# A change to a kernel

A Trainium2 kernel in Tile for eight cores. Each change is traced through the code before it is run; then its result is given, and at the end why.

## The reference

~~~python
import numpy as np
import jax
import jax.numpy as jnp
def _softmax(x, axis=-1):
    return jax.nn.softmax(x, axis=axis)
def _gelu(x):
    return jax.nn.gelu(x, approximate=True)
def _silu(x):
    return jax.nn.silu(x)
def _sigmoid(x):
    return jax.nn.sigmoid(x)
def _layernorm(x, axis=-1, eps=1e-05):
    m = jnp.mean(x, axis=axis, keepdims=True)
    v = jnp.var(x, axis=axis, keepdims=True)
    return (x - m) / jnp.sqrt(v + eps)
def _scatter_add(tgt, idx, src, axis=0):
    return tgt.at[idx].add(src)
def _segment_sum(src, seg, n):
    return jax.ops.segment_sum(src, seg, n)
kernel_name = 'mk_seq_postln_d1_jaxref_r8_8e675a'
def setup_float32(seed: int=0):
    np.random.seed(seed)
    _w = jnp.asarray
    def _L0_attn_setup():
        import jax, jax.numpy as jnp
        import numpy as np
        D_MODEL = 256
        N_HEADS = 16
        D_K = D_MODEL // N_HEADS
        EPS = 1e-06
        key = jax.random.key(0)
        ks = jax.random.split(key, 9)
        s = 1.0 / np.sqrt(D_MODEL)
        return {'x': jax.random.normal(ks[0], (4, 512, D_MODEL), dtype=jnp.float32), 'Wq': jax.random.normal(ks[1], (D_MODEL, D_MODEL), dtype=jnp.float32) * s, 'bq': jnp.zeros((D_MODEL,), dtype=jnp.float32), 'Wk': jax.random.normal(ks[2], (D_MODEL, D_MODEL), dtype=jnp.float32) * s, 'bk': jnp.zeros((D_MODEL,), dtype=jnp.float32), 'Wv': jax.random.normal(ks[3], (D_MODEL, D_MODEL), dtype=jnp.float32) * s, 'bv': jnp.zeros((D_MODEL,), dtype=jnp.float32), 'Wo': jax.random.normal(ks[4], (D_MODEL, D_MODEL), dtype=jnp.float32) * s, 'bo': jnp.zeros((D_MODEL,), dtype=jnp.float32)}
    _L0_attn_in = _L0_attn_setup()
    def _L0_ffn_setup():
        import jax, jax.numpy as jnp
        import numpy as np
        H = 256
        E = 8
        TOPK = 2
        I_MOE = 128
        I_SH = 512
        def _silu_and_mul(gu):
            g, u = jnp.split(gu, 2, axis=-1)
            return jax.nn.silu(g) * u
        key = jax.random.key(0)
        ks = jax.random.split(key, 6)
        s = lambda *sh: 1.0 / np.sqrt(sh[-2])
        hidden_states = jax.random.normal(ks[0], (2, 128, H), dtype=jnp.float32)
        w_gate = jax.random.normal(ks[1], (H, E), dtype=jnp.float32) * (1.0 / np.sqrt(H))
        w_gate_up = jax.random.normal(ks[2], (E, H, 2 * I_MOE), dtype=jnp.float32) * (1.0 / np.sqrt(H))
        w_down = jax.random.normal(ks[3], (E, I_MOE, H), dtype=jnp.float32) * (1.0 / np.sqrt(I_MOE))
        w_sh_gate_up = jax.random.normal(ks[4], (H, 2 * I_SH), dtype=jnp.float32) * (1.0 / np.sqrt(H))
        w_sh_down = jax.random.normal(ks[5], (I_SH, H), dtype=jnp.float32) * (1.0 / np.sqrt(I_SH))
        return {'hidden_states': hidden_states, 'w_gate': w_gate, 'w_gate_up': w_gate_up, 'w_down': w_down, 'w_sh_gate_up': w_sh_gate_up, 'w_sh_down': w_sh_down}
    _L0_ffn_in = _L0_ffn_setup()
    _d = {'L0_attn_x': _L0_attn_in['x'], 'L0_attn_Wq': _L0_attn_in['Wq'], 'L0_attn_bq': _L0_attn_in['bq'], 'L0_attn_Wk': _L0_attn_in['Wk'], 'L0_attn_bk': _L0_attn_in['bk'], 'L0_attn_Wv': _L0_attn_in['Wv'], 'L0_attn_bv': _L0_attn_in['bv'], 'L0_attn_Wo': _L0_attn_in['Wo'], 'L0_attn_bo': _L0_attn_in['bo'], 'L0_ffn_w_gate': _L0_ffn_in['w_gate'], 'L0_ffn_w_gate_up': _L0_ffn_in['w_gate_up'], 'L0_ffn_w_down': _L0_ffn_in['w_down'], 'L0_ffn_w_sh_gate_up': _L0_ffn_in['w_sh_gate_up'], 'L0_ffn_w_sh_down': _L0_ffn_in['w_sh_down']}
    _x0 = _d['L0_attn_x']
    _d['L0_attn_x'] = jax.random.normal(jax.random.fold_in(jax.random.key(0), 1), (4, 512, 256), dtype=_x0.dtype)
    del _x0
    return _d
def reference_float32(L0_attn_x, L0_attn_Wq, L0_attn_bq, L0_attn_Wk, L0_attn_bk, L0_attn_Wv, L0_attn_bv, L0_attn_Wo, L0_attn_bo, L0_ffn_w_gate, L0_ffn_w_gate_up, L0_ffn_w_down, L0_ffn_w_sh_gate_up, L0_ffn_w_sh_down):
    def _L0_attn_ref(x, Wq, bq, Wk, bk, Wv, bv, Wo, bo):
        import jax, jax.numpy as jnp
        import numpy as np
        D_MODEL = 256
        N_HEADS = 16
        D_K = D_MODEL // N_HEADS
        EPS = 1e-06
        b, n, _ = x.shape
        h, d = (N_HEADS, D_K)
        def proj(W, bias):
            y = jnp.einsum('bnm,dm->bnd', x, W) + bias
            return y.reshape(b, n, h, d).transpose(0, 2, 1, 3)
        Q = jax.nn.relu(proj(Wq, bq))
        K = jax.nn.relu(proj(Wk, bk))
        V = proj(Wv, bv)
        pos = jnp.arange(n, dtype=x.dtype)
        decay = jnp.exp(-pos / n)[None, None, :, None]
        Q = Q * decay
        K = K * decay
        KV = jnp.einsum('bhnd,bhne->bhde', K, V)
        Ksum = K.sum(axis=2)
        Z = 1.0 / (jnp.einsum('bhnd,bhd->bhn', Q, Ksum)[..., None] + EPS)
        out = jnp.einsum('bhnd,bhde->bhne', Q, KV) * Z
        out = out.transpose(0, 2, 1, 3).reshape(b, n, h * d)
        return jnp.einsum('bnm,dm->bnd', out, Wo) + bo
    def _L0_ffn_ref(hidden_states, w_gate, w_gate_up, w_down, w_sh_gate_up, w_sh_down):
        import jax, jax.numpy as jnp
        import numpy as np
        H = 256
        E = 8
        TOPK = 2
        I_MOE = 128
        I_SH = 512
        def _silu_and_mul(gu):
            g, u = jnp.split(gu, 2, axis=-1)
            return jax.nn.silu(g) * u
        orig_shape = hidden_states.shape
        x = hidden_states.reshape(-1, orig_shape[-1])
        router_logits = x @ w_gate
        probs = jax.nn.softmax(router_logits, axis=-1)
        topk_w, topk_ids = jax.lax.top_k(probs, TOPK)
        topk_w = topk_w / jnp.sum(topk_w, axis=-1, keepdims=True)
        combine = jnp.sum(topk_w[..., None] * jax.nn.one_hot(topk_ids, E, dtype=x.dtype), axis=1)
        gu = jnp.einsum('th,ehf->etf', x, w_gate_up)
        act = _silu_and_mul(gu)
        eo = jnp.einsum('eti,eih->eth', act, w_down)
        routed = jnp.einsum('te,eth->th', combine, eo)
        shared = _silu_and_mul(x @ w_sh_gate_up) @ w_sh_down
        return (routed + shared).reshape(orig_shape)
    x = L0_attn_x
    x = _layernorm(x + _L0_attn_ref(x, L0_attn_Wq, L0_attn_bq, L0_attn_Wk, L0_attn_bk, L0_attn_Wv, L0_attn_bv, L0_attn_Wo, L0_attn_bo), axis=-1)
    x = _layernorm(x + _L0_ffn_ref(x, L0_ffn_w_gate, L0_ffn_w_gate_up, L0_ffn_w_down, L0_ffn_w_sh_gate_up, L0_ffn_w_sh_down), axis=-1)
    return x
_drawn_inputs = setup_float32
def setup_float32(seed=0):
    import zlib
    import numpy as np
    out = dict(_drawn_inputs(seed))
    spreads = {'L0_attn_bq': (0.0, 0.339),
     'L0_attn_bk': (0.0, 0.394),
     'L0_attn_bv': (0.0, 0.1),
     'L0_attn_bo': (0.0, 0.1)}
    factors = {}
    for name, (base, spread) in spreads.items():
        noise = np.random.default_rng([zlib.crc32(name.encode()), seed]).standard_normal(out[name].shape)
        drawn = base * np.exp(spread * noise) if base else spread * noise
        out[name] = jnp.asarray(drawn.astype(out[name].dtype))
    for name, factor in factors.items():
        out[name] = (out[name] * factor).astype(out[name].dtype)
    return out
def setup_inputs():
    return {k: jnp.asarray(v).astype(jnp.bfloat16) for k, v in setup_float32(0).items()}
def reference(**inputs):
    out = reference_float32(**{k: v.astype(jnp.float32) for k, v in inputs.items()})
    return jax.tree.map(lambda v: v.astype(jnp.bfloat16), out)
~~~

## The kernel

This version passes the check below.

~~~python
import numpy as np
import ml_dtypes
import concourse.bass as bass
import concourse.tile as tile
from concourse import mybir
from concourse.libnrt import PhysicalAddress
from concourse.replica_groups import get_dma_mask_from_physical, logical_to_physical_core_id
BF = mybir.dt.bfloat16
F32 = mybir.dt.float32
ACT = mybir.ActivationFunctionType
ALU = mybir.AluOpType
ENG = mybir.EngineType
def input_shard_spec():
    return {"L0_attn_x": (("core_a", "core_b"), None, None)}
def _constants(nc):
    bf = ml_dtypes.bfloat16
    blk = np.kron(np.eye(8), np.ones((16, 16))).astype(np.float32)
    mask = np.concatenate([blk, blk[:, ::16]], axis=1).astype(bf)
    dec = np.exp(-np.arange(512, dtype=np.float64) / 512.0)
    deck = dec.reshape(4, 128).T.astype(np.float32).copy()
    e = (1e-6 / dec).astype(np.float32)
    hi = e.astype(bf)
    mid = (e - hi.astype(np.float32)).astype(bf)
    lo = (e - hi.astype(np.float32) - mid.astype(np.float32)).astype(bf)
    return (
        nc.inline_tensor(mask, "c_mask"),
        nc.inline_tensor(deck, "c_deck"),
        nc.inline_tensor(np.stack([hi, mid, lo]), "c_eps3"),
    )
def kernel(tc: tile.TileContext, ins: dict, outs: list) -> None:
    nc = tc.nc
    out_rows = outs[0][:].flatten_outer_dims().rearrange("(r t p) f -> t p r f", r=8, t=2)
    x = ins["L0_attn_x"][:].flatten_outer_dims()
    c_mask, c_deck, c_eps3 = _constants(nc)
    with (
        tc.sbuf_pool(name="sb", bufs=1) as sb,
        tc.sbuf_pool(name="wk", bufs=3) as wk,
        tc.sbuf_pool(name="wk4", bufs=5) as wk4,
        tc.psum_pool(name="ps", bufs=2) as ps,
    ):
        order = tc.manual_schedule(engines={ENG.PE, ENG.Activation, ENG.DVE, ENG.Pool, ENG.SP})
        order.__enter__()
        def bank(tag, shape, dt=F32):
            return ps.tile(shape, dt, name="p_" + tag, tag=tag)
        brow = sb.tile([128, 2, 256], BF, name="brow")
        nc.vector.memset(brow[:, 0], 0.0)
        z = sb.tile([128, 512], BF, name="z")
        nc.vector.memset(z[:], 0.0)
        scr = sb.tile([1, 8], F32, name="scr")
        nc.vector.memset(scr[:], 1.0)
        scr2 = sb.tile([1, 8], F32, name="scr2")
        ident = sb.tile([128, 128], BF, name="ident")
        nc.gpsimd.dma_start(out=brow[0:1, 0], in_=ins["L0_attn_bk"][:].unsqueeze(0))
        nc.gpsimd.memset(ident[:], 0.0)
        nc.gpsimd.affine_select(
            out=ident[:], in_=ident[:], compare_op=ALU.not_equal, fill=1.0, base=0,
            pattern=[[-1, 128]], channel_multiplier=1,
        )
        ones = sb.tile([128, 128], BF, name="ones")
        nc.vector.memset(ones[:], 1.0)
        mhalf = sb.tile([128, 1], F32, name="mhalf")
        nc.vector.memset(mhalf[:], -0.5)
        eps5 = sb.tile([128, 1], F32, name="eps5")
        nc.vector.memset(eps5[:], 1e-5)
        nc.vector.memset(brow[:, 1], 0.0)
        x_sb = sb.tile([128, 4, 256], BF, name="x_sb")
        xT = sb.tile([128, 2, 512], BF, name="xT")
        wT = [sb.tile([128, 2, 256], BF, name=f"wT{i}") for i in range(4)]
        wsrc = [ins["L0_attn_" + n][:] for n in ("Wk", "Wv", "Wq", "Wo")]
        wo = sb.tile([128, 2, 256], BF, name="wo")
        eps3 = sb.tile([128, 256], BF, name="eps3")
        nc.sync.dma_start_transpose(xT[:], x)
        for i in (0, 2, 1, 3):
            nc.sync.dma_start_transpose(wT[i][:], wsrc[i])
        nc.sync.dma_start(out=wo[:], in_=wsrc[3].rearrange("(b p) m -> p b m", p=128))
        own = nc.scalar.snap((nc.scalar.partition_id() % 2) * 256)
        nc.scalar.activation(scr2[:], scr[:], ACT.Sqrt)
        nc.scalar.copy(eps3[:], z[:, 0:256])
        xo = sb.tile([128, 2, 256], BF, name="xo")
        nc.scalar.dma_start(out=xo[:], in_=x[bass.ds(own, 256)].rearrange("(t p) f -> p t f", p=128))
        nc.scalar.dma_start(out=eps3[0:3], in_=c_eps3[:, bass.ds(own, 256)])
        deck = sb.tile([128, 4], F32, name="deck")
        nc.gpsimd.dma_start(out=deck[:], in_=c_deck[:])
        nc.gpsimd.dma_start(out=x_sb[:], in_=x.rearrange("(t p) f -> p t f", p=128))
        bqc = sb.tile([128, 2], F32, name="bqc")
        bqh = sb.tile([128, 2], BF, name="bqh")
        nc.gpsimd.dma_start(out=bqh[:], in_=ins["L0_attn_bq"][:].rearrange("(b p) -> p b", p=128))
        mask = sb.tile([128, 136], BF, name="mask")
        nc.gpsimd.dma_start(out=mask[:], in_=c_mask[:])
        bvb = sb.tile([128, 256], BF, name="bvb")
        nc.gpsimd.dma_start(out=bvb[:], in_=ins["L0_attn_bv"][:].unsqueeze(0).to_broadcast([128, 256]))
        wg = sb.tile([128, 2, 8], BF, name="wg")
        nc.gpsimd.dma_start(out=wg[:], in_=ins["L0_ffn_w_gate"][:].rearrange("(k p) e -> p k e", p=128))
        nc.gpsimd.dma_start(out=brow[0:1, 1], in_=ins["L0_attn_bo"][:].unsqueeze(0))
        boc = sb.tile([128, 2], BF, name="boc")
        nc.gpsimd.dma_start(out=boc[:], in_=ins["L0_attn_bo"][:].rearrange("(b p) -> p b", p=128))
        wsgu = sb.tile([128, 2, 1024], BF, name="wsgu")
        nc.sync.dma_start(out=wsgu[:], in_=ins["L0_ffn_w_sh_gate_up"][:].rearrange("(k p) f -> p k f", p=128))
        wgu = [sb.tile([128, 2, 2, 256], BF, name=f"wgu{i}") for i in range(4)]
        wd = [sb.tile([128, 4, 256], BF, name=f"wd{i}") for i in range(2)]
        wsd = sb.tile([128, 4, 256], BF, name="wsd")
        def load_gu(i):
            nc.sync.dma_start(
                out=wgu[i][:],
                in_=ins["L0_ffn_w_gate_up"][2 * i : 2 * i + 2].rearrange("e (k p) f -> p e k f", p=128),
            )
        load_gu(0)
        load_gu(1)
        nc.sync.dma_start(out=wsd[:], in_=ins["L0_ffn_w_sh_down"][:].rearrange("(c p) h -> p c h", p=128))
        load_gu(2)
        load_gu(3)
        for i in range(2):
            nc.sync.dma_start(out=wd[i][:], in_=ins["L0_ffn_w_down"][4 * i : 4 * i + 4].rearrange("e p h -> p e h"))
        junk = bank("c", [128, 512])
        def spin(n, cols=512):
            for _ in range(n):
                nc.tensor.matmul(junk[:, 0:cols], z[:, 0:128], z[:, 0:cols], start=True, stop=True)
        y = [sb.tile([128, 256], BF, name=f"y{t}") for t in range(2)]
        every = [sb.tile([128, 8, 256], BF, name=f"every{t}") for t in range(2)]
        coll = tc.collective(
            replica_groups=[list(range(8))], shared_outs=[every[0][:], every[1][:]], sems=2
        )
        cc = coll.__enter__()
        def gather(t):
            for arm in tc.SwitchCoreId([ENG.Pool, ENG.SP], n=256):
                rank = arm.logical % 8
                first = arm.logical - rank
                def phys(r):
                    return logical_to_physical_core_id(first + r, arm.node_id_4, trn_type="TRN2")
                def mask_from(r):
                    return get_dma_mask_from_physical(phys(r), phys(0))
                if rank == 0:
                    if t == 0:
                        cc.wait_entry_barrier(synchronizes=[every[0][:]])
                    inc = sum(bin(mask_from(r)).count("1") for r in range(1, 8))
                    nc.sync.dma_start(out=out_rows[t][:, 0], in_=y[t][:])
                    cc.wait_inc(cc.sems[t], inc, acquire=[every[t][:]])
                    nc.sync.dma_start(out=out_rows[t][:, 1:8], in_=every[t][:, 1:8])
                else:
                    to = PhysicalAddress.from_phys(phys(0))
                    cc.remote_dma(
                        every[t][:, rank],
                        y[t][:],
                        remote_sem=cc.sems[t],
                        pid=to.pnc,
                        routing_id=to.rid,
                        dma_engine_mask=mask_from(rank),
                    )
        def transposes(p, blocks, plain=False):
            for j, s in enumerate(blocks):
                if plain:
                    nc.tensor.matmul(p[:, j * 128 : (j + 1) * 128], s, ident[:], start=True, stop=True)
                else:
                    nc.tensor.transpose(p[:, j * 128 : (j + 1) * 128], s, ident[:])
        spin(6)
        kk = sb.tile([128, 4, 256], BF, name="kk")
        pk = [bank("acc" if t < 2 else "g", [128, 256]) for t in range(4)]
        def project_k(t):
            p = pk[t]
            for k in range(2):
                nc.tensor.matmul(p[:], xT[:, k, t * 128 : (t + 1) * 128], wT[0][:, k], start=False, stop=k == 1)
            if t != 1:
                nc.vector.tensor_scalar(kk[:, t], p[:], 0.0, deck[:, t : t + 1], ALU.max, ALU.mult)
            else:
                nc.scalar.activation(kk[:, t], p[:], ACT.Relu, scale=deck[:, t : t + 1])
        xoT = sb.tile([128, 2, 256], BF, name="xoT")
        qT = sb.tile([128, 2, 256], BF, name="qT")
        gT = sb.tile([128, 2, 256], BF, name="gT")
        for t in range(2):
            nc.tensor.matmul(pk[t][:], ones[:], brow[:, 0], start=True, stop=False)
        project_k(0)
        project_k(1)
        nc.tensor.matmul(pk[2][:], ones[:], brow[:, 0], start=True, stop=False)
        project_k(2)
        p = bank("u", [128, 512], BF)
        transposes(p, [xo[:, t, k * 128 : (k + 1) * 128] for k in range(2) for t in range(2)])
        nc.scalar.copy(xoT[:], p[:].rearrange("p (k n) -> p k n", k=2))
        nc.tensor.matmul(pk[3][:], ones[:], brow[:, 0], start=True, stop=False)
        project_k(3)
        nc.vector.tensor_copy(bqc[:], bqh[:])
        pg = [ps.tile([128, 256], F32, name=f"pg{m}", tag="acc") for m in range(2)]
        def x_k(t):
            for m in range(2):
                nc.tensor.matmul(
                    pg[m][:], x_sb[:, t, m * 128 : (m + 1) * 128], kk[:, t], start=t == 0, stop=t == 3
                )
        x_k(0)
        x_k(1)
        pq = []
        for b in range(2):
            p = bank("gu"[b], [128, 256])
            for k in range(2):
                nc.tensor.matmul(
                    p[:], wT[2][:, k, b * 128 : (b + 1) * 128], xoT[:, k], start=k == 0, stop=k == 1
                )
            pq.append(p)
        nc.scalar.activation(qT[:, 0], pq[0][:], ACT.Relu, bias=bqh[:, 0:1])
        nc.vector.tensor_scalar(qT[:, 1], pq[1][:], bqc[:, 1:2], 0.0, ALU.add, ALU.max)
        pc = bank("c", [128, 128])
        ksum = pc[:, 0:16].rearrange("p (b h) -> p b h", b=2)
        den = pc[:, 16:48].rearrange("p (t b h) -> p t b h", t=2, b=2)
        for b in range(2):
            for t in range(4):
                nc.tensor.matmul(
                    ksum[:, b], kk[:, t, b * 128 : (b + 1) * 128], ones[:, 0:8], start=t == 0, stop=t == 3
                )
        kz = sb.tile([128, 2, 8], BF, name="kz")
        nc.vector.tensor_mul(kz[:], ksum, mask[:, 128:136].unsqueeze(1).to_broadcast([128, 2, 8]))
        bvk = sb.tile([128, 2, 128], BF, name="bvk")
        nc.gpsimd.tensor_mul(
            bvk[:].rearrange("p b (h e) -> p (b h) e", h=8),
            bvb[:].rearrange("p (b h e) -> p (b h) e", b=2, h=8),
            kz[:].rearrange("p b h -> p (b h)").unsqueeze(2).to_broadcast([128, 16, 16]),
        )
        x_k(2)
        x_k(3)
        nc.vector.tensor_copy(gT[:, 0], pg[0][:])
        nc.scalar.copy(gT[:, 1], pg[1][:])
        kvm = sb.tile([128, 2, 128], BF, name="kvm")
        bank_o = [ps.tile([128, 512], F32, name=f"po{t}", tag="acc") for t in range(2)]
        po = [p[:, 0:256] for p in bank_o]
        wog = bank_o[1][:, 256:272].rearrange("p (b e) -> p b e", b=2)
        wgs = bank_o[1][:, 272:280]
        raw = [pc[:, 72 + 8 * t : 80 + 8 * t] for t in range(2)]
        wogs = sb.tile([128, 2, 2, 8], BF, name="wogs")
        wgc = sb.tile([128, 8], F32, name="wgc")
        def raw_logits(t):
            sl = slice(t * 128, (t + 1) * 128)
            ops = [(xoT[:, b, sl], wg[:, b]) for b in range(2)]
            ops += [(boc[:, b : b + 1].to_broadcast([128, 128]), wg[:, b]) for b in range(2)]
            ops += [(aT[t][:, b], wogs[:, i, b]) for b in range(2) for i in range(2)]
            for i, (l, r) in enumerate(ops):
                nc.tensor.matmul(raw[t], l, r, start=i == 0, stop=i == 7)
        for t in range(2):
            for b in range(2):
                nc.tensor.matmul(
                    den[:, t, b], qT[:, b, t * 128 : (t + 1) * 128], kz[:, b], start=True, stop=False
                )
                nc.tensor.matmul(
                    den[:, t, b], eps3[:, t * 128 : (t + 1) * 128], ones[:, 0:8], start=False, stop=True
                )
        pkv = bank("g", [128, 2, 128])
        for b in range(2):
            for m in range(2):
                nc.tensor.matmul(
                    pkv[:, b], gT[:, m, b * 128 : (b + 1) * 128], wT[1][:, m, b * 128 : (b + 1) * 128],
                    start=m == 0, stop=m == 1,
                )
        for m in range(2):
            for b in range(2):
                nc.tensor.matmul(
                    wog[:, m], wo[:, b, m * 128 : (m + 1) * 128], wg[:, b], start=b == 0, stop=b == 1
                )
        for b in range(2):
            nc.tensor.matmul(wgs, ones[:], wg[:, b], start=b == 0, stop=b == 1)
        rz = sb.tile([128, 32], F32, name="rz")
        rze = [sb.tile([128, 2, 128], BF, name=f"rze{t}") for t in range(2)]
        def expand(t):
            nc.vector.tensor_copy(
                rze[t][:].rearrange("p b (h e) -> p (b h) e", h=8),
                rz[:, t * 16 : (t + 1) * 16].unsqueeze(2).to_broadcast([128, 16, 16]),
            )
        nc.vector.reciprocal(rz[:], pc[:, 16:48])
        expand(0)
        nc.vector.tensor_mul(kvm[:], pkv[:], mask[:, 0:128].unsqueeze(1).to_broadcast([128, 2, 128]))
        expand(1)
        nc.vector.tensor_copy(wogs[:, 0], wog)
        nc.vector.tensor_scalar_mul(wgc[:], wgs, -1.0)
        nc.vector.tensor_sub(wogs[:, 1], wog, wogs[:, 0])
        zb = sb.tile([128, 2, 2, 128], BF, name="zb")
        pn = []
        def inverse(t):
            p = bank("g", [128, 2, 128])
            for b in range(2):
                nc.tensor.matmul(p[:, b], rze[t][:, b], ident[:], start=True, stop=True)
            nc.scalar.copy(zb[:, t], p[:])
        def numerators(t):
            p = bank("u", [128, 2, 128])
            for b in range(2):
                for i, w in enumerate((bvk, kvm)):
                    nc.tensor.matmul(
                        p[:, b], w[:, b], qT[:, b, t * 128 : (t + 1) * 128], start=i == 0, stop=i == 1
                    )
            pn.append(p)
        inverse(0)
        numerators(0)
        inverse(1)
        numerators(1)
        for t in range(2):
            nc.tensor.matmul(po[t], ones[:], brow[:, 1], start=True, stop=False)
            nc.tensor.matmul(po[t], ident[:], xo[:, t], start=False, stop=False)
        aT = [wk.tile([128, 2, 128], BF, name="aT") for t in range(2)]
        for t in range(2):
            nc.vector.tensor_mul(aT[t][:], pn[t][:], zb[:, t])
        def project_out(t):
            for b in range(2):
                nc.tensor.matmul(po[t], aT[t][:, b], wT[3][:, b], start=False, stop=b == 1)
        project_out(0)
        raw_logits(0)
        project_out(1)
        raw_logits(1)
        spin(2)
        comb = [sb.tile([128, 8], BF, name=f"comb{t}") for t in range(2)]
        cb = [sb.tile([128, 8, 128], BF, name=f"cb{t}") for t in range(2)]
        bounce = [tc.dram_tile([8, 128], BF, name=f"bounce{t}") for t in range(2)]
        def router(t, mv, rs):
            l = wk.tile([128, 8], F32, name="l")
            nc.vector.scalar_tensor_tensor(l[:], wgc[:], mv[:, 0:1], raw[t], ALU.mult, ALU.add)
            yield
            mx = wk.tile([128, 8], F32, name="mx")
            nc.vector.max(mx[:], l[:])
            yield
            nb = wk.tile([128, 1], F32, name="nb")
            nc.vector.tensor_scalar(nb[:], mx[:, 0:1], mx[:, 1:2], -0.5, ALU.add, ALU.mult)
            yield
            nbr = wk.tile([128, 1], F32, name="nbr")
            nc.vector.tensor_mul(nbr[:], nb[:], rs[:])
            th = wk.tile([128, 8], F32, name="th")
            nc.scalar.activation(th[:], l[:], ACT.Tanh, bias=nbr[:], scale=rs[:])
            yield
            nc.vector.tensor_scalar(th[:], th[:], 0.5, 0.5, ALU.mult, ALU.add)
            yield
            nc.vector.scalar_tensor_tensor(comb[t][:], l[:], mx[:, 1:2], th[:], ALU.is_ge, ALU.mult)
            nc.sync.dma_start(out=bounce[t][:].rearrange("e n -> n e"), in_=comb[t][:])
            yield
        def spread(t):
            nc.sync.dma_start(out=cb[t][:], in_=bounce[t][:].unsqueeze(0).to_broadcast([128, 8, 128]))
        x1 = [sb.tile([128, 256], BF, name=f"x1_{t}") for t in range(2)]
        def ln_stats(src):
            st = wk.tile([128, 6], F32, name="st")
            nc.vector.bn_stats(st[:], src)
            mv = wk.tile([128, 2], F32, name="mv")
            nc.vector.bn_aggr(mv[:], st[:])
            return mv
        def rstd_act(mv):
            sd = wk.tile([128, 1], F32, name="sd")
            nc.scalar.activation(sd[:], mv[:, 1:2], ACT.Sqrt, bias=eps5[:])
            rs = wk.tile([128, 1], F32, name="rs")
            nc.vector.reciprocal(rs[:], sd[:])
            return rs
        def rstd_pool(mv):
            rs = wk.tile([128, 1], F32, name="rs")
            nc.gpsimd.tensor_scalar_add(rs[:], mv[:, 1:2], 1e-5)
            nc.gpsimd.tensor_tensor(rs[:], rs[:], mhalf[:], ALU.pow)
            return rs
        def ln_apply(dst, src, mv, rs):
            nc.vector.tensor_scalar(dst, src, mv[:, 0:1], rs[:], ALU.subtract, ALU.mult)
        mv = ln_stats(po[0])
        sd = wk.tile([128, 1], F32, name="sd")
        nc.scalar.activation(sd[:], mv[:, 1:2], ACT.Sqrt, bias=eps5[:])
        nc.scalar.activation(scr2[:], scr[:], ACT.Silu)
        zc = sb.tile([128, 256], BF, name="zc")
        nc.vector.tensor_scalar(zc[:], po[0], mv[:, 0:1], None, ALU.subtract)
        rs = wk.tile([128, 1], F32, name="rs")
        nc.vector.reciprocal(rs[:], sd[:])
        r0 = router(0, mv, rs)
        next(r0)
        diag = sb.tile([128, 128], BF, name="diag")
        nc.vector.tensor_scalar_mul(diag[:], ident[:], rs[:])
        x1T = [sb.tile([128, 2, 128], BF, name=f"x1T{t}") for t in range(2)]
        pa = [None, None]
        def x1_transpose(t):
            p = bank("uc"[t], [128, 256], F32 if t == 0 else BF)
            if t == 0:
                for k in range(2):
                    nc.tensor.matmul(
                        p[:, k * 128 : (k + 1) * 128], zc[:, k * 128 : (k + 1) * 128], diag[:], start=True, stop=True
                    )
            else:
                transposes(p, [x1[t][:, k * 128 : (k + 1) * 128] for k in range(2)])
            nc.vector.tensor_copy(x1T[t][:], p[:].rearrange("p (k n) -> p k n", k=2))
        def weight(q, j, off, k):
            if q == 0:
                return wsgu[:, k, off * 512 + j * 128 : off * 512 + (j + 1) * 128]
            e = 4 * (q - 1) + j
            return wgu[e // 2][:, e % 2, k, off * 128 : (off + 1) * 128]
        def gates(t, q, off, js=range(4), tag=None):
            p = bank(tag or "gu"[off], [128, 4, 128])
            for j in js:
                for k in range(2):
                    nc.tensor.matmul(p[:, j], weight(q, j, off, k), x1T[t][:, k], start=k == 0, stop=k == 1)
            return p
        def gate_up(t, q):
            return gates(t, q, 0), gates(t, q, 1)
        def silu(pg):
            sg = wk.tile([128, 4, 128], BF, name="sg")
            nc.scalar.activation(sg[:], pg[:], ACT.Silu)
            return sg
        def times(pu, sg):
            act = wk4.tile([128, 4, 128], BF, name="act")
            nc.vector.tensor_mul(act[:], pu[:], sg[:])
            return act
        def weighted(act, t, q):
            wa = wk.tile([128, 4, 128], BF, name="wa")
            nc.vector.tensor_mul(wa[:], act[:], cb[t][:, 4 * (q - 1) : 4 * q])
            return wa
        def activate_half(pg, pu, i):
            sg = wk.tile([128, 2, 128], BF, name="sgh")
            nc.scalar.activation(sg[:], pg[:, 2 * i : 2 * i + 2], ACT.Silu)
            act = wk.tile([128, 2, 128], BF, name="acth")
            nc.vector.tensor_mul(act[:], pu[:, 2 * i : 2 * i + 2], sg[:])
            return act
        def down(t, q, act, last=False):
            for j in range(4):
                w = wsd[:, j] if q == 0 else wd[q - 1][:, j]
                nc.tensor.matmul(
                    pa[t][:], act[:, j], w, start=False, stop=last and j == 3, skip_group_check=True
                )
        def residual(t):
            pa[t] = ps.tile([128, 256], F32, name=f"pa{t}", tag="acc")
            a, b = (diag, zc) if t == 0 else (ident, x1[1])
            nc.tensor.matmul(pa[t][:], a[:], b[:], start=True, stop=False, skip_group_check=True)
        spin(2)
        next(r0)
        st = wk.tile([128, 6], F32, name="st")
        nc.vector.bn_stats(st[:], po[1])
        next(r0)
        x1_transpose(0)
        next(r0)
        mv1 = wk.tile([128, 2], F32, name="mv")
        nc.vector.bn_aggr(mv1[:], st[:])
        rs1 = rstd_pool(mv1)
        r1 = router(1, mv1, rs1)
        next(r1)
        g = gates(0, 0, 0)
        next(r0)
        next(r1)
        next(r0)
        next(r1)
        sg = silu(g)
        u = gates(0, 0, 1)
        residual(0)
        next(r1)
        g = gates(0, 1, 0)
        a00 = times(u, sg)
        next(r1)
        next(r1)
        sg = silu(g)
        ln_apply(x1[1][:], po[1], mv1, rs1)
        spread(0)
        spread(1)
        u = gates(0, 1, 1)
        a01 = times(u, sg)
        g = gates(0, 2, 0)
        x1_transpose(1)
        u = gates(0, 2, 1)
        a02 = times(u, silu(g))
        down(0, 0, a00)
        residual(1)
        g, u = gate_up(1, 1)
        a11 = times(u, silu(g))
        w01 = weighted(a01, 0, 1)
        w02 = weighted(a02, 0, 2)
        g, u = gate_up(1, 2)
        a12 = times(u, silu(g))
        g = gates(1, 0, 0)
        sg = silu(g)
        down(0, 1, w01)
        down(0, 2, w02, last=True)
        u = gates(1, 0, 1)
        nc.scalar.activation(scr2[:], scr[:], ACT.Sqrt)
        w11 = weighted(a11, 1, 1)
        w12 = weighted(a12, 1, 2)
        down(1, 1, w11)
        down(1, 2, w12)
        mv = ln_stats(pa[0][:])
        a10 = times(u, sg)
        rs = rstd_act(mv)
        ln_apply(y[0][:], pa[0][:], mv, rs)
        gather(0)
        down(1, 0, a10, last=True)
        mv = ln_stats(pa[1][:])
        rs = rstd_act(mv)
        ln_apply(y[1][:], pa[1][:], mv, rs)
        gather(1)
        coll.__exit__(None, None, None)
        order.__exit__(None, None, None)
~~~

## The check

Each version is built for the chip and then run in the instruction-level simulator with its race detector on. The run must end, and the outputs must be finite and agree with the reference within bounds. A version can fail by a data race, a semaphore race, a deadlock, NaN or inf, wrong values, a read of memory that it has not written, or a refusal by the build. The simulator fills memory that was never written with NaN and refuses most reads of bytes that still belong to an earlier tile. Tile gives a tile its slot at its first write; tiles of one tag take their slots in the order in which the code first writes them, while other ready work may be reordered; a deadlock over slots is found when the kernel is built.

## Change 1, to the kernel above

~~~diff
--- before.py
+++ after.py
@@ -159,7 +159,7 @@
             p = pk[t]
             for k in range(2):
                 nc.tensor.matmul(p[:], xT[:, k, t * 128 : (t + 1) * 128], wT[0][:, k], start=False, stop=k == 1)
-            if t != 1:
+            if t % 3 == 0:
                 nc.vector.tensor_scalar(kk[:, t], p[:], 0.0, deck[:, t : t + 1], ALU.max, ALU.mult)
             else:
                 nc.scalar.activation(kk[:, t], p[:], ACT.Relu, scale=deck[:, t : t + 1])
@@ -170,11 +170,11 @@
             nc.tensor.matmul(pk[t][:], ones[:], brow[:, 0], start=True, stop=False)
         project_k(0)
         project_k(1)
+        p = bank("u", [128, 512], BF)
+        transposes(p, [xo[:, t, k * 128 : (k + 1) * 128] for k in range(2) for t in range(2)])
+        nc.vector.tensor_copy(xoT[:], p[:].rearrange("p (k n) -> p k n", k=2))
         nc.tensor.matmul(pk[2][:], ones[:], brow[:, 0], start=True, stop=False)
         project_k(2)
-        p = bank("u", [128, 512], BF)
-        transposes(p, [xo[:, t, k * 128 : (k + 1) * 128] for k in range(2) for t in range(2)])
-        nc.scalar.copy(xoT[:], p[:].rearrange("p (k n) -> p k n", k=2))
         nc.tensor.matmul(pk[3][:], ones[:], brow[:, 0], start=True, stop=False)
         project_k(3)
         nc.vector.tensor_copy(bqc[:], bqh[:])
@@ -184,8 +184,6 @@
                 nc.tensor.matmul(
                     pg[m][:], x_sb[:, t, m * 128 : (m + 1) * 128], kk[:, t], start=t == 0, stop=t == 3
                 )
-        x_k(0)
-        x_k(1)
         pq = []
         for b in range(2):
             p = bank("gu"[b], [128, 256])
@@ -196,9 +194,16 @@
             pq.append(p)
         nc.scalar.activation(qT[:, 0], pq[0][:], ACT.Relu, bias=bqh[:, 0:1])
         nc.vector.tensor_scalar(qT[:, 1], pq[1][:], bqc[:, 1:2], 0.0, ALU.add, ALU.max)
+        x_k(0)
+        x_k(1)
         pc = bank("c", [128, 128])
         ksum = pc[:, 0:16].rearrange("p (b h) -> p b h", b=2)
         den = pc[:, 16:48].rearrange("p (t b h) -> p t b h", t=2, b=2)
+        for t in range(2):
+            nc.tensor.matmul(
+                pc[:, 16 + 16 * t : 32 + 16 * t], eps3[:, t * 128 : (t + 1) * 128], ones[:, 0:16],
+                start=True, stop=False, skip_group_check=True,
+            )
         for b in range(2):
             for t in range(4):
                 nc.tensor.matmul(
@@ -234,10 +239,8 @@
         for t in range(2):
             for b in range(2):
                 nc.tensor.matmul(
-                    den[:, t, b], qT[:, b, t * 128 : (t + 1) * 128], kz[:, b], start=True, stop=False
-                )
-                nc.tensor.matmul(
-                    den[:, t, b], eps3[:, t * 128 : (t + 1) * 128], ones[:, 0:8], start=False, stop=True
+                    den[:, t, b], qT[:, b, t * 128 : (t + 1) * 128], kz[:, b], start=False, stop=True,
+                    skip_group_check=True,
                 )
         pkv = bank("g", [128, 2, 128])
         for b in range(2):
@@ -277,7 +280,7 @@
         def numerators(t):
             p = bank("u", [128, 2, 128])
             for b in range(2):
-                for i, w in enumerate((bvk, kvm)):
+                for i, w in enumerate((kvm, bvk)):
                     nc.tensor.matmul(
                         p[:, b], w[:, b], qT[:, b, t * 128 : (t + 1) * 128], start=i == 0, stop=i == 1
                     )
~~~

### Trace

1. Hunks in diff order.
   - (a) `project_k` evicts t=0,3 on the vector engine and t=1,2 on the scalar engine. It touches `kk`, `deck`, and the `acc` and `g` banks.
   - (b) The `xo` transposes (tag `u`) move before `pk[2]`'s bias matmul. Their eviction into `xoT` becomes `nc.vector.tensor_copy`.
   - (c) `x_k(0)` and `x_k(1)` move after the q projection and its evictions (tag `acc`, `pg`).
   - (d) Two eps matmuls now write `pc[:, 16:32]` and `pc[:, 32:48]` before the `ksum` matmuls (tag `c`).
   - (e) The `den` matmuls become `start=False, stop=True`, and the later eps matmuls are gone.
   - (f) `numerators` accumulates `kvm` before `bvk`.

2. Hunk (a). For t=0..3, `t % 3 == 0` gives vector, scalar, scalar, vector. Both forms compute max(p,0)·deck, since the decay in `deck` is positive and relu(scale·p) equals scale·relu(p). `kk[:, 2]` still has a writer before `x_k(2)`. Closed.

3. Hunk (b). Who writes `xo` before the transposes? `nc.scalar.dma_start(out=xo[:] ...)` was issued far earlier, and the tile dependency makes the PE wait for it. The blocks are j=0..3 = (k0,t0),(k0,t1),(k1,t0),(k1,t1). The view `"p (k n) -> p k n"` with k=2 therefore gives 256 token columns per k, as `xoT` needs. The output is 512 bf16 = 1024 bytes, within one 2 KiB bank. A bf16 read of PSUM by VectorE is legal. Each run has 128 elements and starts 4-byte aligned, so the paired two-byte writes of a PE transpose land in place. This bank holds no open accumulation.

4. Can the new order form a cycle? PE: pk0, pk1, transposes, pk2, pk3, q, x_k(0). Vector: kk0, xoT, kk3, bqc, qT1. Scalar: kk1, kk2, qT0. Each eviction needs only PE work placed before it.
   - Tag `g`: pk2, pk3, then `pq[0]`, which waits for the scalar read of pk2. That read depends only on `project_k(2)`.
   - Tag `u`: transpose tile, then `pq[1]` in the second slot. `numerators` comes later.
   - Tag `acc`: pk0, pk1, then pg0, pg1, which wait for the kk0 and kk1 reads. `po` waits for the gT copies, which follow `x_k(3)`.
   - No wait points forward.

5. Hunk (c). `pg[m]` for m=0,1 are two tiles and so two banks. `x_k(0)` has `start=True` in each, t=1 and 2 add, and t=3 stops. What lands between is q work before t=0, and eps and ksum work in `pc`'s bank. The bits of `pg`'s banks are untouched between trips.

6. Hunk (d), operands. `eps3[:, t*128:(t+1)*128]` is K=128 by M=128. Rows 0..2 come from the DMA and the rest are zero from `nc.scalar.copy(eps3[:], z[:, 0:256])`. `ones[:, 0:16]` is N=16. The outputs are columns 16..31 and 32..47, which are `den[:, 0]` and `den[:, 1]` with b and h flattened. Shapes agree. `pc` is now first written here. Its tag order stays junk, `pc`, then later `c` tiles, so the slot is sound.

7. Does the eps value survive to the `den` matmul? All of `pc` is one bank, and the output covers four quadrants.
   - eps t=0, `start=True`: clears all bits of the bank, sets columns 16..31.
   - eps t=1, `start=True`: clears again, sets 32..47. Columns 16..31 keep data with clear bits.
   - ksum b=0, t=0, `start=t == 0`: clears the whole bank, sets columns 0..7. t=1..3 accumulate there.
   - ksum b=1, t=0: clears again, sets 8..15. Group b=0 has already finished, so ksum itself is right.

   The Trainium skill's PSUM page says `first_mm` clears the bits of the whole 2 KiB bank on the quadrants touched. It adds that a matmul without it overwrites where the bit is clear.

8. Hunk (e). `den[:, t, b]`, `start=False`, is called for (0,0), (0,1), (1,0), (1,1). Each covers 8 columns whose bits are clear after step 7, so each overwrites. Final `pc[:, 16:48]` is q·Ksum with no eps. This defect is certain on every schedule. The bits are defined, the bytes are written, and no stale data is added.

9. Does losing eps reach the output? `nc.vector.reciprocal(rz[:], pc[:, 16:48])` takes 1/den. Ksum sums 512 relu keys with decays between 1 and 0.37, so each entry is on the order of 100. A row with any positive q has den far above 1e-6/dec, and the shift vanishes below bf16 precision.
   The exception is a head whose 16 q values are all zero after relu. Then den = 0, rz = inf, and `inverse` multiplies inf by ident's zeros, giving NaN for a whole feature row.
   q is close to a zero-mean normal of spread 1 with symmetric biases, so the chance per token and head averages 2^-16. There are 4·512·16 = 32768 pairs, hence about 0.5 expected and roughly a 0.4 chance of at least one. The drawn data cannot be computed here.

10. Could the group check object to the group structure? The eps matmuls have `stop=False` and `skip_group_check=True`. The ksum matmuls keep the check and start in the same bank. Whether a skipped group counts as open for a checked one is not shown. The Trainium skill says the hardware raises no error for it.

11. Ordering around `pc`. `kz` reads ksum on vector, and the `den` matmuls need `kz`, so they follow it. `reciprocal` reads after the last `den` write. `raw_logits` later clears bits only, and its columns 72..87 are disjoint from den. Removing the late eps matmuls removes no other wait, because `eps3` is now awaited earlier. No bank conflict appears.

12. Hunk (f). `kvm` is ready after its vector multiply, and `bvk` after its Pool multiply. Both precede use by tile dependency. The sum is the same in either order, and `start=i == 0` and `stop=i == 1` bracket each b. The b=0 group ends before b=1 starts in the shared bank.

13. Weighing. The only real fault is the lost eps of steps 7 and 8, which is certain but numerically invisible unless a token-head has all sixteen q at zero. Then NaN would come first. A refusal by the group check is a smaller possibility. The riskiest new access is `den` with `start=False`. It writes finite, near-exact sums because the last ksum `start=True` leaves its bits clear. The forecast leans to a pass, with NaN as the main alternative.

Verdict before the run: it passes the check (chance of passing: 57 in 100).

### Result

The version produced NaN or inf.

~~~text
concourse.bass_interp.WorkerFailure: Worker process crashed during simulation: 3 (exit code 1), 4 (exit code 1), 7 (exit code 1)
Worker 3 raised bass_rust.NonfiniteError: rz_280 has 16 nonfinite elements, 0.048828125%
(The other workers' errors are in this exception's `raised`, and on stderr.)
~~~

## Trying a fix

Steps 7 to 9 found it. Worker 3's message names `rz_280`, with 16 nonfinite elements (0.048828125%): the infinite reciprocals of step 9. The eps sums need their bits set when `den` accumulates, so they must follow the ksum starts and clear the bank only once.

~~~diff
--- before.py
+++ after.py
@@ -200,14 +200,14 @@
         ksum = pc[:, 0:16].rearrange("p (b h) -> p b h", b=2)
         den = pc[:, 16:48].rearrange("p (t b h) -> p t b h", t=2, b=2)
+        for b in range(2):
+            for t in range(4):
+                nc.tensor.matmul(
+                    ksum[:, b], kk[:, t, b * 128 : (b + 1) * 128], ones[:, 0:8], start=t == 0, stop=t == 3
+                )
         for t in range(2):
             nc.tensor.matmul(
                 pc[:, 16 + 16 * t : 32 + 16 * t], eps3[:, t * 128 : (t + 1) * 128], ones[:, 0:16],
-                start=True, stop=False, skip_group_check=True,
+                start=t == 0, stop=False, skip_group_check=True,
             )
-        for b in range(2):
-            for t in range(4):
-                nc.tensor.matmul(
-                    ksum[:, b], kk[:, t, b * 128 : (b + 1) * 128], ones[:, 0:8], start=t == 0, stop=t == 3
-                )
         kz = sb.tile([128, 2, 8], BF, name="kz")
         nc.vector.tensor_mul(kz[:], ksum, mask[:, 128:136].unsqueeze(1).to_broadcast([128, 2, 8]))
~~~

Both ksum groups end before the first eps matmul clears the bank; their data stays for `kz`. The second eps matmul has `start=False`, finds clear bits in columns 32..47, overwrites and sets them. No start follows before `den`, so all four `den` blocks add to eps and every reciprocal is finite. Tags and space are unchanged. The remaining risk is the group check or a second fault hidden by the early stop; both look small. Chance of passing: 90 in 100.

The patched version passed the check.

The run confirms that the reordered eps matmuls pass; the patched version was not run on a chip. The patch cures the fault, but eps no longer precedes ksum. "must follow the ksum starts" holds only while those starts are kept: by the written bits alone, eps could stay first if its second matmul and all ksum matmuls had `start=False`. "infinite reciprocals": the message fits one, read 16 times through `to_broadcast([128, 16, 16])` in `expand`, a view of 32768 elements.

## Why change 1 failed

The Trainium skill's PSUM page gives the deciding rule: on the quadrants it touches, a matmul with the flag clears the written bits of the whole bank and keeps the data, and a later matmul without it overwrites where the bit is clear. Before the change each eps matmul directly followed its own `den` group's start, so no other start came between the two terms of a sum.

On a chip the term is lost too, by bit behaviour measured on trn2, so zero denominators reach the reciprocal; this is harm and not only a checker's objection. The chip run itself is not run.

The trace in hindsight. Steps 7 and 8 reached the cause. The estimate in step 9 and the weighing in step 13 went wrong: "hence about 0.5 expected and roughly a 0.4 chance of at least one", then a forecast that "leans to a pass". Step 13 also says that `den` with `start=False` writes "near-exact sums"; that fails exactly where the sum without eps is 0. The count 32768 · 2^-16 = 0.5 is a rough average over bias draws, but one draw of `L0_attn_bq` with spread 0.339 is shared by every token of a head. A head with mostly negative biases can raise its own rate well above 2^-16, so 0.4 was no estimate for the fixed data. `reference` keeps `+ EPS` inside the reciprocal for this row. A certain loss of that guard deserved a forecast of NaN or inf.

Step 9 rightly gave `rz = inf` and a NaN in `inverse`, but the check stopped earlier, at the infinite value in `rz` itself. Step 10's doubt about a refusal did not come about: the failing version was built and simulated. The patched version keeps `skip_group_check=True` on the eps and `den` matmuls and passed too.

To carry over. When a matmul that seeds a sum is moved away from its accumulating partner, list every `start=True` issued between the two in that bank and on a quadrant of the seed, since each clears the seed's written bits there. If the lost term guards a reciprocal behind a relu, treat an exactly zero denominator as reachable.
